# A change to a kernel

A Trainium2 kernel in raw Bass. Each change is traced through the code before it is run; then its result is given, and at the end why.

## The inputs

The reference program's inputs, by name, type and shape:

~~~text
x: float32 [32, 64, 512]
ctx_4096: float32 [32, 64, 512]
pos_BxS2: int32 [32, 64]
mask_BxSxS2_ik0: int32 [32, 64, 64]
L0_xattn_Wq: float32 [512, 4096]
L0_xattn_Wk: float32 [512, 1024]
L0_xattn_Wv: float32 [512, 1024]
L0_xattn_Wo: float32 [4096, 512]
L0_ffn_kernel: float32 [512, 512]
L0_ffn_bias: float32 [512]
~~~

## The kernel

This version passes the check below. Parts that the changes do not touch are left out, as marked.

~~~python
from contextlib import ExitStack
import numpy as np
import concourse.bass as bass
from concourse import mybir
F32 = mybir.dt.float32
F32R = mybir.dt.float32r
BF16 = mybir.dt.bfloat16
FP16 = mybir.dt.float16
I32 = mybir.dt.int32
U32 = mybir.dt.uint32
U8 = mybir.dt.uint8
ALU = mybir.AluOpType
ACT = mybir.ActivationFunctionType
AX = mybir.AxisListType
HALVES = 2
GROUPS = 8
CHUNKS = 2
STEPS = HALVES * GROUPS * CHUNKS
PAIRS = 4 * STEPS
HALF = 8 * GROUPS
RAW = 4
WO_RING = 6
PROJ = 3
SCALE = float(1.0 / np.sqrt(np.float32(128.0)))
FIRST = -4
class Queue:
    def __init__(self, sem):
        self.sem, self.count, self.items = sem, 0, []
    def add(self, made, fn, *waits):
        self.items.append((fn, waits, made))
class Program:
    def __init__(self):
        self.at = {}
        self.prod = {}
    def done_by(self, queue, name):
        queue.count += 1
        assert name not in self.at, name
        self.at[name] = (queue.sem, queue.count)
# ... lines 39 to 51 left out
def group_of(step):
    return (step // CHUNKS) % GROUPS
def build(nc, x, ctxT, pos, mask, wq, wk, wv, wo, fkT, fbias, table, eye, out):
    ctx = ExitStack()
    with ctx:
        def sb(name, shape, dt):
            return ctx.enter_context(nc.sbuf_tensor(name, shape, dt))
        def pb(name, shape):
            return ctx.enter_context(nc.psum_tensor(name, shape, F32))
        def sem(name):
            return ctx.enter_context(nc.semaphore(name))
        XH, XL = sb("XH", [128, 4, 1024], F32R), sb("XL", [128, 4, 1024], F32R)
        CH, CL = sb("CH", [128, 4, 1024], F32R), sb("CL", [128, 4, 1024], F32R)
        acc = sb("acc", [128, 8, 512], F32)
        COS, SIN = sb("COS", [128, 1024], F32), sb("SIN", [128, 1024], F32)
        qT = sb("qT", [128, 2, 8, 4, 64], F32)
        kT = sb("kT", [128, 2, 512], F32)
        VS, PS = sb("VS", [128, 2, 8, 256], F32R), sb("PS", [128, 2, 256], F32R)
        ROWS = slice(0, 64), slice(64, 128)
        QH, QL = sb("QH", [128, 4, 4, 128], F32R), sb("QL", [128, 4, 4, 128], F32R)
        KH, KL = sb("KH", [128, 4, 128], F32R), sb("KL", [128, 4, 128], F32R)
        UH, UL = sb("UH", [128, 4, 256], F32R), sb("UL", [128, 4, 256], F32R)
        OH, OL = sb("OH", [128, WO_RING, 512], F32R), sb("OL", [128, WO_RING, 512], F32R)
        raw = sb("raw", [128, RAW, 512], F32)
        AH, AL = sb("AH", [128, 2, 4, 128], F32R), sb("AL", [128, 2, 4, 128], F32R)
        t2 = sb("t2", [128, 512], F32)
        PL = sb("PL", [128, 256], F32R)
        sm = sb("sm", [128, 2, 256], F32)
        ident = sb("ident", [128, 128], F32)
        mk = sb("mk", [128, 8, 128], U8)
        W4 = sb("W4", [128, 4, 512], BF16)
        F = sb("F", [128, 1024], FP16)
        FH, FL = (F[:, 512 * i:512 * i + 512].rearrange("p (k t) -> p k t", k=4) for i in range(2))
        tiny = sb("tiny", [128, 76], F32)
        st6, mv0, ve0, rs0 = tiny[:, 0:6], tiny[:, 6:8], tiny[:, 8:9], tiny[:, 9:10]
        mhalf, neg = tiny[:, 10:11], tiny[:, 11:12]
        nmx, rsum, rinv = tiny[:, 12:16], tiny[:, 16:20], tiny[:, 20:24]
        idx = tiny[:, 28:44]
        amax, pw = tiny[:, 44:60], tiny[:, 60:76]
        proj = pb("proj", [128, PROJ, 512])
        pS = pb("pS", [128, 512])
        pT = pb("pT", [128, 512])
        pV = pb("pV", [128, 2, 512])
        pO = pb("pO", [128, 512])
        P = Program()
        pe, act, dve, pool, sp = (Queue(sem("s_" + n)) for n in ("pe", "act", "dve", "pool", "sp"))
        names = {id(pe): "pe"}
        def add(queue, made, fn, *waits):
            if made is not None:
                P.done_by(queue, made)
            queue.add(made, fn, *waits)
        def dma(queue, name, dst, src, slot_sem, count, *waits):
            P.at[name] = (slot_sem, count)
            P.prod[(id(queue), len(queue.items))] = [name]
            queue.add(None, lambda e: (e.dma_start(dst, src).then_inc(slot_sem, 16), None)[1], *waits)
        s_fk = sem("s_fk")
        s_eye, s_pos = sem("s_eye"), sem("s_pos")
# ... lines 109 to 111 left out
        s_cs = [sem(f"s_cs{j}") for j in range(8)]
        dma(sp, "POS", idx.bitcast(I32), pos, s_pos, 16)
        dma(sp, "X0", acc[:, 0, :], x[0], s_acc[0], 16)
        dma(sp, "EYE", ident[:, :], eye, s_eye, 16)
        for j in range(1, 4):
            dma(sp, f"X{j}", acc[:, j, :], x[j], s_acc[j], 16)
        add(dve, "MHALF", lambda e: e.memset(mhalf, -0.5))
        add(dve, "NEG", lambda e: e.memset(neg, -1.0e9))
        pf, pn = amax, pw
        add(dve, "IX1", lambda e: e.tensor_copy(pf, idx.bitcast(I32)), "POS")
        add(dve, "IX2", lambda e: e.tensor_scalar(pn, pf, 0.0, 512.0, ALU.is_lt, ALU.mult), "IX1")
        add(dve, "IX3", lambda e: e.tensor_tensor(pf, pf, pn, ALU.add), "IX2")
        add(dve, "IX4", lambda e: e.tensor_scalar(pn, pf, 0.0, 511.0, ALU.max, ALU.min), "IX3")
        add(dve, "IDX", lambda e: e.tensor_copy(idx.bitcast(U32), pn), "IX4")
        ring = {"n": 0, "free": [None] * RAW, "sem": [0] * RAW, "gather": [0] * 8}
        def hold(result=None):
            place = ring["n"] % RAW
            ring["n"] += 1
            free = ring["free"][place]
            assert free != "taken", "the ring comes round before the place is released"
            ring["free"][place] = result or "taken"
            return place, free
        def take(name, loads, result=None):
            place, free = hold(result)
            for i, (dst, src) in enumerate(loads(raw[:, place, :])):
                ring["sem"][place] += 16
                dma(sp, f"{name}.{i}" if i + 1 < len(loads(raw[:, place, :])) else name, dst, src,
                    s_raw[place], ring["sem"][place], free)
            return place
        def release(place, result):
            ring["free"][place] = result
        banks = {"n": 0, "free": [None] * PROJ}
        def bank():
            b = banks["n"] % PROJ
            banks["n"] += 1
            return b, banks["free"][b]
        def bank_free(b, result):
            banks["free"][b] = result
        t2_free = {"by": None}
        scores_free = {"by": None}
        def split(name, hi, lo, src, view, free, on_dve=False):
            place = take(name + ".raw", lambda r: [(view(r), src)])
            r = view(raw[:, place, :])
            add(act, name + ".hi", lambda e: e.copy(hi, r), name + ".raw", *free)
            add(dve if on_dve else pool, name, lambda e: e.tensor_tensor(lo, r, hi.bitcast(F32), ALU.subtract),
                name + ".hi")
            release(place, name)
        k4 = lambda r: r.rearrange("p (k d) -> p k d", k=4)
        def w_q(G, h):
            g = G % GROUPS
            split(f"WQ{G}.{h}", QH[:, h], QL[:, h], wq[4 * g + h], k4, [f"QP{4 * (2 * G - 1) + h}"] if G else [])
        def w_k(G):
            split(f"WK{G}", KH[:, :, :], KL[:, :, :], wk[G % GROUPS], k4, [f"KP{2 * G - 1}"] if G else [])
        def w_v(G):
            E = G - G % 2
            c = slice(128 * (G % 2), 128 * (G % 2) + 128)
            split(f"WV{G}", UH[:, :, c], UL[:, :, c], wv[G % GROUPS], k4, [f"VP{2 * E - 3}.3"] if E else [])
        def w_o(G, h):
            J = 4 * G + h
            r = J % WO_RING
            free = [f"OP{8 * ((J - WO_RING) // 4) + 7}"] if J >= WO_RING else []
            split(f"WO{G}.{h}", OH[:, r], OL[:, r], wo[4 * (G % GROUPS) + h], lambda v: v, free)
        def c_tile(s, t):
            T = 8 * (s // 16) + 4 * (s % 2) + t
            c = slice(512 * (s % 2) + 128 * t, 512 * (s % 2) + 128 * t + 128)
            free = [f"KP{s - 2}", f"VP{s - 4}.3"] if s >= 16 else []
            split(f"C{s}.{t}", CH[:, :, c], CL[:, :, c], ctxT[T], k4, free, s < 2)
        def place_of(tag):
            if tag in ("LN0", "LN1", "LN2", "LN3"):
                T = int(tag[2:])
                return amax[:, 2 * T:2 * T + 2], amax[:, 8 + T:9 + T], amax[:, 12 + T:13 + T]
            return mv0, ve0, rs0
        def statistics(tag, src, factor, *waits):
            mv, ve, rs = place_of(tag)
            add(dve, tag + ".st", lambda e: e.bn_stats(st6, src), *waits)
            add(dve, tag + ".mv", lambda e: e.bn_aggr(mv, st6), tag + ".st")
            add(dve, tag + ".ve", lambda e: e.tensor_scalar(ve, mv[:, 1:2], 1e-5, 1.0 / factor ** 2, ALU.add, ALU.mult),
                tag + ".mv")
            add(pool, tag + ".rs", lambda e: e.tensor_tensor(rs, ve, mhalf, ALU.pow), tag + ".ve", "MHALF")
        def normalise(tag, dst, src, free):
            mv, ve, rs = place_of(tag)
            add(dve, tag + ".xn", lambda e: e.tensor_scalar(dst, src, mv[:, 0:1], rs, ALU.subtract, ALU.mult),
                tag + ".rs", free)
        def turn(tag, src, n, made_by):
            b, free = bank()
            def go(e):
                for k in range(n):
                    i = e.transpose(proj[:, b, 128 * k:128 * k + 128], src[:, 128 * k:128 * k + 128], ident[:, :])
                return i
            add(pe, tag, go, made_by, free, "EYE")
            return b, proj[:, b, 0:128 * n].rearrange("p (k t) -> p k t", k=n)
        def x_tile(s, t):
            j = 4 * (s % 2) + t
            T = 8 * (s // 16) + j
            if s < 16:
                src, here = acc[:, j, :], f"X{T}"
                if T < 6:
                    dst, free = (qT[:, 0] if T < 4 else qT[:, 1]).rearrange("p a h t -> p (a h t)"), None
# ... lines 210 to 229 left out
        def gather(T):
            if T < 8:
                free = None
                dst = (sm[:, T] if T < 2 else t2[:, 256 * T - 512:256 * T - 256]) if T < 4 else (
                    qT[:, 1].rearrange("p a h t -> p (a h t)")[:, 256 * T - 1024:256 * T - 768])
            else:
                dst = F[:, 512 * (T % 2):512 * (T % 2) + 512].bitcast(F32)
                free = "Q7.T" if T < 10 else f"CT{T - 2}"
            ring["gather"][T % 8] += 16
            s_g = s_cs[T % 8]
            P.at[f"CS{T}"] = (s_g, ring["gather"][T % 8])
            P.prod[(id(pool), len(pool.items))] = [f"CS{T}"]
            pool.add(None, lambda e: (e.indirect_dma_start(
                out=dst, out_offset=None, in_=table,
                in_offset=bass.IndirectOffsetOnAxis(ap=idx[:, T:T + 1].bitcast(U32), axis=0)
            ).then_inc(s_g, 16), None)[1], free, "IDX")
            gathered[T] = dst
        gathered = {}
        def rope_tile(s, t):
            j = 4 * (s % 2) + t
            T = 8 * (s // 16) + j
            src = gathered[T]
            where = (pS, pT, pO, pV[:, 0])[T] if T < 4 else pS
            v = where[:, 256:512].rearrange("p (k t) -> p k t", k=2)
            def go(e):
                for k in range(2):
                    i = e.transpose(v[:, k], src[:, 128 * k:128 * k + 128], ident[:, :])
                return i
            add(pe, f"CT{T}", go, f"CS{T}", scores_free["by"] if T >= 4 else None, "EYE")
            c = slice(128 * j, 128 * j + 128)
            free = [f"QR{4 * (s - 2) + 3}.t", f"KR{s - 2}.t"] if s >= 16 else []
            add(act, f"COS{T}", lambda e: e.copy(COS[:, c], v[:, 0, :]), f"CT{T}", *free)
            add(act, f"SIN{T}", lambda e: e.copy(SIN[:, c], v[:, 1, :]), f"CT{T}")
            scores_free["by"] = f"SIN{T}"
        def mask_pair(half, j):
            m = HALF * half + j
            p = 8 * half + j
            place = take(f"MR{m}", lambda r: [
                (r[64 * i:64 * i + 64, 0:128].rearrange("q (b k) -> q b k", b=2).bitcast(I32),
                 mask[2 * p:2 * p + 2].rearrange("b q k -> q b k")) for i in range(2)])
            free = [f"SM{m - 8}"] if half else []
            add(dve, f"MK{m}", lambda e: e.tensor_scalar(mk[:, j, :], raw[:, place, 0:128].bitcast(I32), 0.0, None,
                                                         ALU.is_equal), f"MR{m}", *free)
            release(place, f"MK{m}")
        def three(e, dst, left, right, first=True, last=True):
            n = len(left)
            for k in range(n):
                (lh, ll), (rh, rl) = left[k], right[k]
                e.matmul(dst, lh, rh, start=first and k == 0, stop=False)
                e.matmul(dst, lh, rl, start=False, stop=False)
                i = e.matmul(dst, ll, rh, start=False, stop=last and k == n - 1)
            return i
        def rotate(tag, b, dst, j0, free):
            c = slice(512 * j0, 512 * j0 + 512)
            src = proj[:, b, :]
            add(dve, tag + ".c", lambda e: e.tensor_tensor(
                dst, src.rearrange("p (a t) -> p a t", t=64), COS[:, c].rearrange("p (a t) -> p a t", t=64), ALU.mult),
                *free)
            add(dve, None, lambda e: e.tensor_tensor(t2[0:64, :], src[64:128], SIN[64:128, c], ALU.mult),
                t2_free["by"])
            add(dve, tag + ".t", lambda e: e.tensor_tensor(t2[64:128, :], src[0:64], SIN[0:64, c], ALU.mult))
            bank_free(b, tag + ".t")
            add(pool, tag, lambda e: e.tensor_tensor(
                dst, dst, t2[:, :].rearrange("p (a t) -> p a t", t=64), ALU.add), tag + ".c", tag + ".t")
            t2_free["by"] = tag
        def tiles(s):
            return [8 * (s // 16) + 4 * (s % 2) + t for t in range(4)]
        def project_q(n):
            s, h = n // 4, n % 4
            G = s // 2
            b, free = bank()
            c = slice(512 * (s % 2), 512 * (s % 2) + 512)
            waits = [f"WQ{G}.{h}", free] + ([f"XL{T}" for T in tiles(s)] if h == 0 and s % 16 < 2 else [])
            add(pe, f"QP{n}", lambda e: three(e, proj[:, b, :], [(QH[:, h, k], QL[:, h, k]) for k in range(4)],
                                              [(XH[:, k, c], XL[:, k, c]) for k in range(4)]), *waits)
            need = [f"QP{n}"] + ([f"QK{4 * (s - 2) + 3}"] if s >= 2 else [])
            need += [f"SIN{T}" for T in tiles(s)] if h == 0 and s % 16 < 2 else []
            need += ["CT7", "XT5"] if s == 1 else ["XT3", "CT3"] if s == 0 else []
            rotate(f"QR{n}", b, qT[:, s % 2, :, h, :], s % 2, need)
        def project_k(s):
            G = s // 2
            b, free = bank()
            c = slice(512 * (s % 2), 512 * (s % 2) + 512)
            waits = [f"WK{G}", free] + ([f"C{s}.{t}" for t in range(4)] if s % 16 < 2 else [])
            add(pe, f"KP{s}", lambda e: three(e, proj[:, b, :], [(KH[:, k], KL[:, k]) for k in range(4)],
                                              [(CH[:, k, c], CL[:, k, c]) for k in range(4)]), *waits)
            need = [f"KP{s}"] + ([f"QK{4 * (s - 2) + 3}"] if s >= 2 else [])
            rotate(f"KR{s}", b, kT[:, s % 2, :].rearrange("p (a t) -> p a t", t=64), s % 2, need)
        def project_v(s, t):
            G = s // 2
            b, free = bank()
            j = 4 * (s % 2) + t
            c = slice(128 * j, 128 * j + 128)
            waits = [f"WV{G}", f"WV{G + 1}", f"C{s - s % 16 + s % 2}.{t}", free]
            add(pe, f"VP{s}.{t}", lambda e: three(e, proj[:, b, 0:256], [(CH[:, k, c], CL[:, k, c]) for k in range(4)],
                                                  [(UH[:, k, :], UL[:, k, :]) for k in range(4)]), *waits)
            free = [f"PV{4 * (s - 2) + t}"] if s >= 2 else []
            for i in range(2):
                add(act, f"VH{s}.{t}.{i}", lambda e, i=i: e.copy(VS[ROWS[i], i, j, :], proj[ROWS[i], b, 0:256]),
                    f"VP{s}.{t}", *free)
            for i in range(2):
                add(dve, f"VL{s}.{t}" if i else None, lambda e, i=i: e.tensor_tensor(
                    VS[ROWS[1 - i], i, j, :], proj[ROWS[i], b, 0:256], VS[ROWS[i], i, j, :].bitcast(F32),
                    ALU.subtract), f"VH{s}.{t}.{i}")
            bank_free(b, f"VL{s}.{t}")
        def scores(m):
            s, p = m // 4, m % 4
            def go(e):
                for hp in range(2):
                    for b in range(2):
                        i = e.matmul(pS[:, 128 * hp + 64 * b:128 * hp + 64 * b + 64],
                                     qT[:, s % 2, 2 * p + b, 2 * hp:2 * hp + 2, :].rearrange("p h t -> p (h t)"),
                                     kT[:, s % 2, 128 * p + 64 * b:128 * p + 64 * b + 64], start=True, stop=True)
                return i
            add(pe, f"QK{m}", go, f"QR{4 * s + 3}", f"KR{s}", scores_free["by"])
            scores_free["by"] = f"SC{m}"
            v = sm[:, m % 2, :]
            add(act, f"SC{m}", lambda e: e.mul(v, pS[:, 0:256], SCALE), f"QK{m}", f"PT{m - 2}" if m >= 2 else None)
        def soft_max(m):
            v = sm[:, m % 2, :]
            v4 = v.rearrange("p (a k) -> p a k", a=4)
            j = m % 8
            add(dve, f"SM{m}", lambda e: e.copy_predicated(
                v.rearrange("p (h k) -> p h k", h=2), mk[:, j:j + 1, :].broadcast_to([128, 2, 128]),
                neg.unsqueeze(2).broadcast_to([128, 2, 128])), f"SC{m}", "NEG", f"MK{m - m % HALF + j}")
            add(dve, f"MX{m}", lambda e: e.tensor_reduce(nmx, v4, AX.X, ALU.max, negate=True), f"SM{m}")
        def exponent(m):
            v4 = sm[:, m % 2, :].rearrange("p (a k) -> p a k", a=4)
            for a in range(4):
                add(act, f"EX{m}" if a == 3 else None, lambda e, a=a: e.activation(
                    v4[:, a], v4[:, a], ACT.Exp, bias=nmx[:, a:a + 1], accum_out=rsum[:, a:a + 1]), f"MX{m}",
                    f"RI{m - 1}" if m else None)
        def divide(m):
            v4 = sm[:, m % 2, :].rearrange("p (a k) -> p a k", a=4)
            add(dve, f"RI{m}", lambda e: e.reciprocal(rinv, rsum), f"EX{m}")
            add(dve, f"PN{m}", lambda e: e.tensor_tensor(v4, v4, rinv.unsqueeze(2).broadcast_to([128, 4, 64]),
                                                         ALU.mult), f"RI{m}")
        def turn_p(m):
            def go(e):
                for hp in range(2):
                    i = e.transpose(pT[:, 128 * hp:128 * hp + 128], sm[:, m % 2, 128 * hp:128 * hp + 128], ident[:, :])
                return i
            add(pe, f"PT{m}", go, f"PN{m}", *([f"PL{m - 1}", f"PX{m - 1}"] if m else []))
        def turned_p(m):
            for i in range(2):
                add(act, f"PH{m}.{i}", lambda e, i=i: e.copy(PS[ROWS[i], i, :], pT[ROWS[i], 0:256]), f"PT{m}",
                    f"PV{m - 1}" if m else None)
        def turned_px(m):
            for i in range(2):
                add(act, f"PX{m}" if i else None, lambda e, i=i: e.copy(
                    PS[ROWS[1 - i], i, :], PS[ROWS[i], i, :].bitcast(F32)), f"PH{m}.{i}")
        def turned_pl(m):
            for i in range(2):
                add(dve, f"PL{m}" if i else None, lambda e, i=i: e.tensor_tensor(
                    PL[ROWS[i], :], pT[ROWS[i], 0:256], PS[ROWS[i], i, :].bitcast(F32),
                    ALU.subtract), f"PH{m}.{i}")
        def values(m):
            s, p = m // 4, m % 4
            G = s // 2
            j = 4 * (s % 2) + p
            c = slice(128 * (G % 2), 128 * (G % 2) + 128)
            sv = s - 2 * (G % 2)
            def go(e):
                for b in range(2):
                    r = ROWS[b]
                    e.matmul(pV[:, b, 0:256], VS[:, b, j, c], PS[:, b, :], start=True, stop=False)
                    i = e.matmul(pV[:, b, 0:256], VS[r, b, j, c], PL[r, :], start=False, stop=True)
                return i
            add(pe, f"PV{m}", go, f"PL{m}", f"PX{m}", f"VL{sv}.{p}", f"AL{m - 1}" if m else None)
        def attended(m):
            d = AH[:, m % 2].rearrange("p h (b t) -> p b h t", b=2)
            v = pV[:, :, 0:256].rearrange("p b (h t) -> p b h t", h=4)
            add(act, f"AH{m}", lambda e: e.copy(d, v), f"PV{m}", f"OP{m - 2}" if m >= 2 else None)
        def attended_l(m):
            d = AH[:, m % 2].rearrange("p h (b t) -> p b h t", b=2).bitcast(F32)
            o = AL[:, m % 2].rearrange("p h (b t) -> p b h t", b=2)
            v = pV[:, :, 0:256].rearrange("p b (h t) -> p b h t", h=4)
            add(dve, f"AL{m}", lambda e: e.tensor_tensor(o, v, d, ALU.subtract), f"AH{m}")
        def project_o(m):
            G = m // 8
            rs_ = [(4 * G + h) % WO_RING for h in range(4)]
            if m % 8 == 0:
                def high(e, h):
                    for a in (AH, AL):
                        e.matmul(pO[:, :], a[:, m % 2, h], OH[:, rs_[h]], start=h == 0 and a is AH, stop=False)
                def low(e, h):
                    return e.matmul(pO[:, :], AH[:, m % 2, h], OL[:, rs_[h]], start=False, stop=h == 3)
# ... lines 417 to 423 left out
        def accumulate(m):
            j = m % 8
            T = 8 * (m // HALF) + j
            first = m % HALF < 8
            add(dve, f"AC{m}", lambda e: e.tensor_tensor(acc[:, j, :], pO[:, :], acc[:, j, :], ALU.add), f"OP{m}",
                f"X{T}" if first else f"AC{m - 8}", f"LN{T}.xn" if first and T < 8 else None)
        def ffn_tile(m):
            j = m % 8
            here, free = hold(f"FT{m}")
            dst = raw[:, here, :]
            statistics(f"LF{m}", acc[:, j, :], 1024.0, f"AC{m}")
            yield
            normalise(f"LF{m}", dst, acc[:, j, :], free)
            place = take(f"FC{m}", lambda r: [(r, fbias)])
            add(pool, f"FB{m}", lambda e: e.tensor_tensor(acc[:, j, :], acc[:, j, :], raw[:, place, :], ALU.add),
                f"LF{m}.xn", f"FC{m}")
            release(place, f"FB{m}")
            yield
            b, v = turn(f"FT{m}", dst, 4, f"LF{m}.xn")
            prev = m - 1 if m % 8 else m - HALF + 7
            add(act, f"FH{m}", lambda e: e.copy(FH[:, :, :], v), f"FT{m}", f"FM{prev}" if prev >= 56 else "CT15")
            add(dve, f"FL{m}", lambda e: e.tensor_tensor(FL[:, :, :], v, FH[:, :, :], ALU.subtract), f"FH{m}")
            bank_free(b, f"FL{m}")
            yield
        def ffn(m):
            j = m % 8
            T = 8 * (m // HALF) + j
            b, free = bank()
            def go(e):
                for k in range(4):
                    e.matmul(proj[:, b, :], FH[:, k], W4[:, k], start=k == 0, stop=False)
                    i = e.matmul(proj[:, b, :], FL[:, k], W4[:, k], start=False, stop=k == 3)
                return i
# ... lines 457 to 460 left out
        A, B = (F[:, 512 * i:512 * i + 512].bitcast(F32) for i in range(2))
        last_quant = {"by": None, "load": None}
        def quantise(i):
# ... lines 464 to 497 left out
            add(dve, t + "B", lambda e: e.scalar_tensor_tensor(
                B.bitcast(U32), raw[:, place, 0:256].bitcast(U32), 0x80000000, A.bitcast(U32),
                ALU.bitwise_and, ALU.bitwise_or), f"{t}18", f"FS{i}")
            release(place, t + "B")
            last_quant["load"] = t + "B"
            yield
            yield
            yield
            b, v = turn(t + "T", B, 2, t + "B")
            add(act, f"W4.{i}", lambda e: e.copy(W4[:, 2 * (i % 2):2 * (i % 2) + 2, c], v), t + "T")
            bank_free(b, f"W4.{i}")
            last_quant["by"] = t + "T"
            yield
        def load_x(half, j):
            T = 8 * half + j
            waits = [f"OUT{T - 8}"] if half else []
            dma(sp, f"X{T}", acc[:, j, :], x[T], s_acc[j], 16 * (half + 1), *waits)
        jobs = {}
        def at(slot, *job):
            jobs.setdefault(max(slot, FIRST), []).append(job)
        for G in range(HALVES * GROUPS):
            for h in range(0 if G else 1, 3):
                at(8 * G - 3 + h, w_q, G, h)
            at(8 * G - 1, w_k, G)
            at(8 * G + 1, w_q, G, 3)
            if G % 2 == 0:
                at(8 * G + 1, w_v, G)
                at(8 * G + 2, w_v, G + 1)
            at(8 * G + 3, w_o, G, 0)
            at(8 * G + 4, w_o, G, 1)
            at(8 * G + 8, w_o, G, 2)
            at(8 * G + 8, w_o, G, 3)
        for half in range(HALVES):
            s = 16 * half
            for t in range(4):
                at(4 * (s - 1) + t if half else (-2, -1, 0, 0)[t], c_tile, s, t)
                at(4 * s + t - (1 if half else 0) + (0 if half else 1), c_tile, s + 1, t)
            for j in range(8):
                at(4 * s + 1 + j if not half else 4 * s - 2 + j, mask_pair, half, j)
        end = PAIRS + 13
        x_slots = {-2: 4, -1: 5, 0: 6, 1: 7}
        x_slots.update({HALF - 4 + t: 8 + t for t in range(8)})
        weights = (None for i in range(8) for _ in quantise(i))
        rope_slots = {t: (4 + t,) for t in range(4)}
        rope_slots.update({HALF - 4 + t: (8 + t,) for t in range(8)})
        ffn_slots = {HALF + 4 + t: HALF - 8 + t for t in range(8)}
        ffn_slots.update({PAIRS + 2 + t: PAIRS - 8 + t for t in range(8)})
        def turn_rope(T):
            rope_tile(16 * (T // 8) + T % 8 // 4, T % 4)
            if 8 <= T < 14:
                gather(T + 2)
        first = [x_tile(0, t) for t in range(4)]
        for t in range(4):
            gather(t)
            next(first[t])
        for t in range(4):
            next(first[t])
        for t in range(4):
            next(first[t])
            if t == 0:
                w_q(0, 0)
        for t in range(4):
            rope_tile(0, t)
        for n in range(FIRST, end):
            m = n - 5
            if 0 <= n - 9 < PAIRS:
                accumulate(n - 9)
            staged = []
            if n in ffn_slots:
                staged.append(ffn_tile(ffn_slots[n]))
            if n in x_slots:
                T = x_slots[n]
                staged.append(x_tile(16 * (T // 8) + T % 8 // 4, T % 4))
            assert len(staged) < 2
            if staged:
                next(staged[0])
            early = jobs.get(n, [])
            for job in [q for q in early if q[0] is w_o and q[2] >= 2]:
                job[0](*job[1:])
            if 0 <= n < PAIRS:
                project_q(n)
            if 0 <= m < PAIRS:
                scores(m)
                soft_max(m)
            for tile in staged:
                next(tile)
            if 0 <= m - 1 < PAIRS:
                turn_p(m - 1)
                turned_p(m - 1)
                turned_pl(m - 1)
            if 0 <= m < PAIRS:
                exponent(m)
                divide(m)
            if 0 <= m - 1 < PAIRS:
                turned_px(m - 1)
            if 0 <= m - 2 < PAIRS:
                values(m - 2)
                attended(m - 2)
                attended_l(m - 2)
            for job in [q for q in early if not (q[0] is w_o and q[2] >= 2)]:
                job[0](*job[1:])
            if n < 0:
                gather(n + 8)
            if n == HALF - 5:
                gather(8)
                gather(9)
            if n in rope_slots:
                turn_rope(rope_slots[n][0])
            if 0 <= n < PAIRS and n % 4 == 1:
                project_k(n // 4)
            s, t = (n - 3) // 4, (n - 3) % 4
            if 0 <= s < STEPS and group_of(s) % 2 == 0:
                project_v(s, t)
            if n >= 10:
                for _ in range(3):
                    next(weights, None)
            if n - 1 in ffn_slots:
                ffn(ffn_slots[n - 1])
            if len(rope_slots.get(n, ())) > 1:
                turn_rope(rope_slots[n][1])
            if n in x_slots and x_slots[n] % 4 == 3 and len(staged) == 1:
                next(staged.pop())
            if 0 <= n - 8 < PAIRS:
                project_o(n - 8)
            for tile in staged:
                next(tile)
            if n == FIRST:
                for j in range(4, 8):
# ... lines 626 to 628 left out
        for T in (8 * (HALVES - 1) + j for j in range(8)):
# ... lines 630 to 632 left out
        def _(eng):
            P.issue(sp, eng)
        @block.tensor
        def _(eng):
            P.issue(pe, eng)
        @block.scalar
        def _(eng):
            P.issue(act, eng)
        @block.vector
        def _(eng):
            P.issue(dve, eng)
        @block.gpsimd
        def _(eng):
            P.issue(pool, eng)
def rope_table():
    inv = (np.float32(1.0) / np.float32(10000.0) ** (np.arange(0, 128, 2, dtype=np.float32) / np.float32(128)))
    f = np.arange(512, dtype=np.float32)[:, None] * inv.astype(np.float32)[None, :]
    c, s = np.cos(f), np.sin(f)
    return np.ascontiguousarray(np.concatenate([c, c, s, -s], axis=1).astype(np.float32))
def kernel(x, ctx_4096, pos_BxS2, mask_BxSxS2_ik0, L0_xattn_Wq, L0_xattn_Wk, L0_xattn_Wv, L0_xattn_Wo,
# ... lines 653 to 672 left out
    aps = [nc.dram_tensor(n, a.shape, mybir.dt.from_np(a.dtype), kind="ExternalInput").ap() for n, a in arrays.items()]
    out = nc.dram_tensor("out", (16, 128, 512), F32, kind="ExternalOutput").ap()
# ... lines 675 to 678 left out
~~~

## The check

Each version is built for the chip and then run in the instruction-level simulator with its race detector on. The run must end, and the outputs must be finite and agree with the reference within bounds. A version can fail by a data race, a semaphore race, a deadlock, NaN or inf, wrong values, a read of memory that it has not written, or a refusal by the build. The simulator fills memory that was never written with NaN and refuses most reads of bytes that still belong to an earlier tile.

## Change 1, to the kernel above

~~~diff
--- before.py
+++ after.py
@@ -82,12 +82,19 @@
         W4 = sb("W4", [128, 4, 512], BF16)
         F = sb("F", [128, 1024], FP16)
         FH, FL = (F[:, 512 * i:512 * i + 512].rearrange("p (k t) -> p k t", k=4) for i in range(2))
-        tiny = sb("tiny", [128, 76], F32)
+        th = sb("th", [128, 512], FP16)
+        tiny = sb("tiny", [128, 80], F32)
         st6, mv0, ve0, rs0 = tiny[:, 0:6], tiny[:, 6:8], tiny[:, 8:9], tiny[:, 9:10]
         mhalf, neg = tiny[:, 10:11], tiny[:, 11:12]
-        nmx, rsum, rinv = tiny[:, 12:16], tiny[:, 16:20], tiny[:, 20:24]
+        nmx, rsum, ssq, cq = tiny[:, 12:16], tiny[:, 16:20], tiny[:, 20:24], tiny[:, 24:28]
         idx = tiny[:, 28:44]
         amax, pw = tiny[:, 44:60], tiny[:, 60:76]
+        kw, kc, ck = tiny[:, 28:29], tiny[:, 29:31], tiny[:, 31:32]
+        u, uq, ssc = tiny[:, 52:56], tiny[:, 56:60], tiny[:, 68:76]
+        one, v1, ssk, ik = tiny[:, 76:77], tiny[:, 77:78], tiny[:, 78:79], tiny[:, 79:80]
+        q16 = qT[:].rearrange("p s a h t -> p (s a h t)").bitcast(FP16).rearrange(
+            "p (s a h t two) -> p s a h t two", s=2, a=8, h=4, two=2)
+        k16 = kT[:].rearrange("p s t -> p (s t)").bitcast(FP16).rearrange("p (s t two) -> p s t two", s=2, two=2)
         proj = pb("proj", [128, PROJ, 512])
         pS = pb("pS", [128, 512])
         pT = pb("pT", [128, 512])
@@ -116,6 +123,7 @@
         for j in range(1, 4):
             dma(sp, f"X{j}", acc[:, j, :], x[j], s_acc[j], 16)
         add(dve, "MHALF", lambda e: e.memset(mhalf, -0.5))
+        add(dve, "ONE", lambda e: e.memset(one, 1.0))
         add(dve, "NEG", lambda e: e.memset(neg, -1.0e9))
         pf, pn = amax, pw
         add(dve, "IX1", lambda e: e.tensor_copy(pf, idx.bitcast(I32)), "POS")
@@ -149,19 +157,24 @@
             banks["free"][b] = result
         t2_free = {"by": None}
         scores_free = {"by": None}
-        def split(name, hi, lo, src, view, free, on_dve=False):
+        turned = {"by": None}
+        def split(name, hi, lo, src, view, free, on_dve=False, squares=None, *squares_free):
             place = take(name + ".raw", lambda r: [(view(r), src)])
             r = view(raw[:, place, :])
             add(act, name + ".hi", lambda e: e.copy(hi, r), name + ".raw", *free)
+            if squares is not None:
+                add(act, name + ".sq", lambda e: e.activation(lo, r, ACT.Square, accum_out=squares), *squares_free)
             add(dve if on_dve else pool, name, lambda e: e.tensor_tensor(lo, r, hi.bitcast(F32), ALU.subtract),
-                name + ".hi")
+                name + ".sq" if squares is not None else name + ".hi")
             release(place, name)
         k4 = lambda r: r.rearrange("p (k d) -> p k d", k=4)
         def w_q(G, h):
             g = G % GROUPS
-            split(f"WQ{G}.{h}", QH[:, h], QL[:, h], wq[4 * g + h], k4, [f"QP{4 * (2 * G - 1) + h}"] if G else [])
+            split(f"WQ{G}.{h}", QH[:, h], QL[:, h], wq[4 * g + h], k4, [f"QP{4 * (2 * G - 1) + h}"] if G else [],
+                  False, ssq[:, h:h + 1], f"NQ{G - 1}.{h}.s" if G else None)
         def w_k(G):
-            split(f"WK{G}", KH[:, :, :], KL[:, :, :], wk[G % GROUPS], k4, [f"KP{2 * G - 1}"] if G else [])
+            split(f"WK{G}", KH[:, :, :], KL[:, :, :], wk[G % GROUPS], k4, [f"KP{2 * G - 1}"] if G else [],
+                  False, ssk, f"NK{G - 1}.s" if G else "LN3.xn")
         def w_v(G):
             E = G - G % 2
             c = slice(128 * (G % 2), 128 * (G % 2) + 128)
@@ -175,7 +188,58 @@
             T = 8 * (s // 16) + 4 * (s % 2) + t
             c = slice(512 * (s % 2) + 128 * t, 512 * (s % 2) + 128 * t + 128)
             free = [f"KP{s - 2}", f"VP{s - 4}.3"] if s >= 16 else []
-            split(f"C{s}.{t}", CH[:, :, c], CL[:, :, c], ctxT[T], k4, free, s < 2)
+            split(f"C{s}.{t}", CH[:, :, c], CL[:, :, c], ctxT[T], k4, free, s < 2,
+                  ssc[:, 4 * (s % 2) + t:4 * (s % 2) + t + 1], f"NC{s - 16}.s" if s >= 16 else "LN3.xn")
+        def norm_q(G, h):
+            return f"NQ{G}.{h}", ssq[:, h:h + 1], 60000.0 / 32.0, cq[:, h:h + 1], [f"WQ{G}.{h}.sq"]
+        def norm_k(G):
+            return f"NK{G}", ssk, 200.0, kw, [f"WK{G}.sq"]
+        def norm_c(s):
+            return (f"NC{s}", ssc[:, 4 * (s % 2):4 * (s % 2) + 4], 200.0, kc[:, s % 2:s % 2 + 1],
+                    [f"C{s}.{t}.sq" for t in range(4)])
+        def add_up(these):
+            free = scores_free["by"]
+            for i, (tag, sums, target, scale, made_by) in enumerate(these):
+                add(pe, tag + ".s", lambda e, i=i, sums=sums: e.matmul(
+                    pS[:, 256 + 8 * i:256 + 8 * i + sums.shape[-1]], one.broadcast_to([128, 128]), sums, start=True,
+                    stop=True), free, "ONE", *made_by)
+            scores_free["by"] = these[-1][0] + ".v"
+            yield
+            for i, (tag, sums, target, scale, made_by) in enumerate(these):
+                add(dve, tag + ".v", lambda e, i=i, sums=sums, scale=scale: e.tensor_reduce(
+                    scale, pS[:, 256 + 8 * i:256 + 8 * i + sums.shape[-1]], AX.X, ALU.add), these[-1][0] + ".s",
+                    None if tag[1] == "Q" else "CS7")
+            for tag, sums, target, scale, made_by in these:
+                add(dve, tag + ".w", lambda e, scale=scale, target=target: e.tensor_scalar(
+                    scale, scale, 1e-30, 1.0 / target ** 2, ALU.max, ALU.mult), tag + ".v")
+                add(pool, tag + ".p", lambda e, scale=scale: e.tensor_tensor(scale, scale, mhalf, ALU.pow), tag + ".w",
+                    "MHALF")
+            yield
+            for tag, sums, target, scale, made_by in these:
+                add(dve, tag, lambda e, scale=scale: e.tensor_scalar(scale.bitcast(I32), scale.bitcast(I32), 0x7F800000,
+                                                                     None, ALU.bitwise_and), tag + ".p")
+                if tag[1] == "Q":
+                    undo_q(*(int(i) for i in tag[2:].split(".")))
+            yield
+        def undo_q(G, h):
+            c = slice(2 * (G % 2) + h // 2, 2 * (G % 2) + h // 2 + 1)
+            rows = ROWS[h % 2]
+            add(dve, f"UI{G}.{h}", lambda e: e.tensor_scalar(
+                uq[rows, c].bitcast(I32), cq[rows, h:h + 1].bitcast(I32), -1.0, float(0x7F000000), ALU.mult, ALU.add),
+                f"NQ{G}.{h}")
+            add(dve, f"UQ{G}.{h}", lambda e: e.tensor_scalar(uq[rows, c], uq[rows, c], SCALE, None, ALU.mult),
+                f"UI{G}.{h}")
+        def scale_k(s):
+            sc = s if s % 16 < 2 else s - s % 16 + s % 2
+            add(dve, f"CK{s}", lambda e: e.tensor_tensor(ck, kw, kc[:, s % 2:s % 2 + 1], ALU.mult), f"NK{s // 2}",
+                f"NC{sc}")
+            add(dve, f"IK{s}", lambda e: e.tensor_scalar(ik.bitcast(I32), ck.bitcast(I32), -1.0, float(0x7F000000),
+                                                         ALU.mult, ALU.add), f"CK{s}")
+        def undo(s):
+            G = s // 2
+            add(dve, f"U{s}", lambda e: e.tensor_scalar(
+                u[:, 2 * (s % 2):2 * (s % 2) + 2], uq[:, 2 * (G % 2):2 * (G % 2) + 2], ik, None, ALU.mult), f"IK{s}",
+                *[f"UQ{G}.{h}" for h in range(4)])
         def place_of(tag):
             if tag in ("LN0", "LN1", "LN2", "LN3"):
                 T = int(tag[2:])
@@ -261,6 +325,8 @@
             add(act, f"COS{T}", lambda e: e.copy(COS[:, c], v[:, 0, :]), f"CT{T}", *free)
             add(act, f"SIN{T}", lambda e: e.copy(SIN[:, c], v[:, 1, :]), f"CT{T}")
             scores_free["by"] = f"SIN{T}"
+            if T == 1:
+                turned["by"] = f"SIN{T}"
         def mask_pair(half, j):
             m = HALF * half + j
             p = 8 * half + j
@@ -279,19 +345,30 @@
                 e.matmul(dst, lh, rl, start=False, stop=False)
                 i = e.matmul(dst, ll, rh, start=False, stop=last and k == n - 1)
             return i
-        def rotate(tag, b, dst, j0, free):
+        def rotate(tag, b, dst, c16, j0, scale, free):
             c = slice(512 * j0, 512 * j0 + 512)
             src = proj[:, b, :]
-            add(dve, tag + ".c", lambda e: e.tensor_tensor(
-                dst, src.rearrange("p (a t) -> p a t", t=64), COS[:, c].rearrange("p (a t) -> p a t", t=64), ALU.mult),
-                *free)
-            add(dve, None, lambda e: e.tensor_tensor(t2[0:64, :], src[64:128], SIN[64:128, c], ALU.mult),
-                t2_free["by"])
-            add(dve, tag + ".t", lambda e: e.tensor_tensor(t2[64:128, :], src[0:64], SIN[0:64, c], ALU.mult))
+            at3 = lambda a: a.rearrange("p (a t) -> p a t", t=64)
+            add(dve, tag + ".c", lambda e: e.scalar_tensor_tensor(dst, at3(src), scale, at3(COS[:, c]), ALU.mult,
+                                                                  ALU.mult), *free)
+            add(dve, None, lambda e: e.scalar_tensor_tensor(t2[0:64, :], src[64:128], scale[64:128], SIN[64:128, c],
+                                                            ALU.mult, ALU.mult), t2_free["by"])
+            add(dve, tag + ".t", lambda e: e.scalar_tensor_tensor(t2[64:128, :], src[0:64], scale[0:64],
+                                                                  SIN[0:64, c], ALU.mult, ALU.mult))
             bank_free(b, tag + ".t")
-            add(pool, tag, lambda e: e.tensor_tensor(
-                dst, dst, t2[:, :].rearrange("p (a t) -> p a t", t=64), ALU.add), tag + ".c", tag + ".t")
-            t2_free["by"] = tag
+            add(pool, tag + ".a", lambda e: e.tensor_tensor(dst, dst, at3(t2[:, :]), ALU.add), tag + ".c", tag + ".t")
+            t2_free["by"] = tag + ".a"
+            pending.append((tag, dst, c16))
+        pending = []
+        th_free = {"by": None}
+        def finish():
+            for tag, dst, c16 in pending:
+                h3 = th[:, :].rearrange("p (a t) -> p a t", t=64)
+                add(act, tag + ".h", lambda e: e.copy(h3, dst), tag + ".a", tag + ".t", th_free["by"])
+                add(pool, tag + ".l", lambda e: e.tensor_tensor(c16[..., 1], dst, h3, ALU.subtract), tag + ".h")
+                add(act, tag, lambda e: e.copy(c16[..., 0], h3), tag + ".l")
+                th_free["by"] = tag
+            pending.clear()
         def tiles(s):
             return [8 * (s // 16) + 4 * (s % 2) + t for t in range(4)]
         def project_q(n):
@@ -305,7 +382,8 @@
             need = [f"QP{n}"] + ([f"QK{4 * (s - 2) + 3}"] if s >= 2 else [])
             need += [f"SIN{T}" for T in tiles(s)] if h == 0 and s % 16 < 2 else []
             need += ["CT7", "XT5"] if s == 1 else ["XT3", "CT3"] if s == 0 else []
-            rotate(f"QR{n}", b, qT[:, s % 2, :, h, :], s % 2, need)
+            need += [f"NQ{G}.{h}"]
+            rotate(f"QR{n}", b, qT[:, s % 2, :, h, :], q16[:, s % 2, :, h], s % 2, cq[:, h:h + 1], need)
         def project_k(s):
             G = s // 2
             b, free = bank()
@@ -314,7 +392,9 @@
             add(pe, f"KP{s}", lambda e: three(e, proj[:, b, :], [(KH[:, k], KL[:, k]) for k in range(4)],
                                               [(CH[:, k, c], CL[:, k, c]) for k in range(4)]), *waits)
             need = [f"KP{s}"] + ([f"QK{4 * (s - 2) + 3}"] if s >= 2 else [])
-            rotate(f"KR{s}", b, kT[:, s % 2, :].rearrange("p (a t) -> p a t", t=64), s % 2, need)
+            scale_k(s)
+            rotate(f"KR{s}", b, kT[:, s % 2, :].rearrange("p (a t) -> p a t", t=64),
+                   k16[:, s % 2].rearrange("p (a t) two -> p a t two", t=64), s % 2, ck, need + [f"CK{s}"])
         def project_v(s, t):
             G = s // 2
             b, free = bank()
@@ -337,14 +417,22 @@
             def go(e):
                 for hp in range(2):
                     for b in range(2):
-                        i = e.matmul(pS[:, 128 * hp + 64 * b:128 * hp + 64 * b + 64],
-                                     qT[:, s % 2, 2 * p + b, 2 * hp:2 * hp + 2, :].rearrange("p h t -> p (h t)"),
-                                     kT[:, s % 2, 128 * p + 64 * b:128 * p + 64 * b + 64], start=True, stop=True)
+                        d = pS[:, 128 * hp + 64 * b:128 * hp + 64 * b + 64]
+                        q = [q16[:, s % 2, 2 * p + b, 2 * hp:2 * hp + 2, :, i].rearrange("p h t -> p (h t)")
+                             for i in range(2)]
+                        k = [k16[:, s % 2, 128 * p + 64 * b:128 * p + 64 * b + 64, i] for i in range(2)]
+                        e.matmul(d, q[0], k[0], start=True, stop=False)
+                        e.matmul(d, q[0], k[1], start=False, stop=False)
+                        i = e.matmul(d, q[1], k[0], start=False, stop=True)
                 return i
             add(pe, f"QK{m}", go, f"QR{4 * s + 3}", f"KR{s}", scores_free["by"])
             scores_free["by"] = f"SC{m}"
             v = sm[:, m % 2, :]
-            add(act, f"SC{m}", lambda e: e.mul(v, pS[:, 0:256], SCALE), f"QK{m}", f"PT{m - 2}" if m >= 2 else None)
+            for hp in range(2):
+                c = slice(128 * hp, 128 * hp + 128)
+                add(act, f"SC{m}" if hp else None, lambda e, c=c, hp=hp: e.mul(
+                    v[:, c], pS[:, c], u[:, 2 * (s % 2) + hp:2 * (s % 2) + hp + 1]), f"QK{m}", f"U{s}",
+                    f"PT{m - 2}" if m >= 2 else None)
         def soft_max(m):
             v = sm[:, m % 2, :]
             v4 = v.rearrange("p (a k) -> p a k", a=4)
@@ -361,15 +449,16 @@
                     f"RI{m - 1}" if m else None)
         def divide(m):
             v4 = sm[:, m % 2, :].rearrange("p (a k) -> p a k", a=4)
-            add(dve, f"RI{m}", lambda e: e.reciprocal(rinv, rsum), f"EX{m}")
-            add(dve, f"PN{m}", lambda e: e.tensor_tensor(v4, v4, rinv.unsqueeze(2).broadcast_to([128, 4, 64]),
+            add(dve, f"RI{m}", lambda e: e.reciprocal(rsum, rsum), f"EX{m}")
+            add(dve, f"PN{m}", lambda e: e.tensor_tensor(v4, v4, rsum.unsqueeze(2).broadcast_to([128, 4, 64]),
                                                          ALU.mult), f"RI{m}")
         def turn_p(m):
             def go(e):
                 for hp in range(2):
                     i = e.transpose(pT[:, 128 * hp:128 * hp + 128], sm[:, m % 2, 128 * hp:128 * hp + 128], ident[:, :])
                 return i
-            add(pe, f"PT{m}", go, f"PN{m}", *([f"PL{m - 1}", f"PX{m - 1}"] if m else []))
+            add(pe, f"PT{m}", go, f"PN{m}", turned["by"], *([f"PL{m - 1}", f"PX{m - 1}"] if m else []))
+            turned["by"] = f"PL{m}"
         def turned_p(m):
             for i in range(2):
                 add(act, f"PH{m}.{i}", lambda e, i=i: e.copy(PS[ROWS[i], i, :], pT[ROWS[i], 0:256]), f"PT{m}",
@@ -527,11 +616,18 @@
             at(8 * G + 4, w_o, G, 1)
             at(8 * G + 8, w_o, G, 2)
             at(8 * G + 8, w_o, G, 3)
+        norms = {}
+        for G in range(HALVES * GROUPS):
+            for h, slot in enumerate((-2, -1, 0, 2)):
+                norms.setdefault(8 * G + slot, []).append(norm_q(G, h))
+            norms.setdefault(8 * G, []).append(norm_k(G))
+        for s in (0, 1, 16, 17):
+            norms.setdefault(4 * s, []).append(norm_c(s))
         for half in range(HALVES):
             s = 16 * half
             for t in range(4):
-                at(4 * (s - 1) + t if half else (-2, -1, 0, 0)[t], c_tile, s, t)
-                at(4 * s + t - (1 if half else 0) + (0 if half else 1), c_tile, s + 1, t)
+                at(4 * (s - 1) + t if half else (-2, -2, -1, -1)[t], c_tile, s, t)
+                at(4 * s + t - 1 if half else (1, 2, 3, 3)[t], c_tile, s + 1, t)
             for j in range(8):
                 at(4 * s + 1 + j if not half else 4 * s - 2 + j, mask_pair, half, j)
         end = PAIRS + 13
@@ -558,10 +654,15 @@
                 w_q(0, 0)
         for t in range(4):
             rope_tile(0, t)
+        adding = []
         for n in range(FIRST, end):
             m = n - 5
             if 0 <= n - 9 < PAIRS:
                 accumulate(n - 9)
+            if n % 4 == 1 and 5 <= n and n // 4 <= STEPS:
+                undo(n // 4 - 1)
+            if adding and n - 1 not in rope_slots:
+                next(adding[0])
             staged = []
             if n in ffn_slots:
                 staged.append(ffn_tile(ffn_slots[n]))
@@ -574,6 +675,8 @@
             early = jobs.get(n, [])
             for job in [q for q in early if q[0] is w_o and q[2] >= 2]:
                 job[0](*job[1:])
+            if adding:
+                next(adding.pop())
             if 0 <= n < PAIRS:
                 project_q(n)
             if 0 <= m < PAIRS:
@@ -585,15 +688,21 @@
                 turn_p(m - 1)
                 turned_p(m - 1)
                 turned_pl(m - 1)
-            if 0 <= m < PAIRS:
-                exponent(m)
-                divide(m)
-            if 0 <= m - 1 < PAIRS:
-                turned_px(m - 1)
             if 0 <= m - 2 < PAIRS:
                 values(m - 2)
                 attended(m - 2)
                 attended_l(m - 2)
+            if 0 <= m < PAIRS:
+                exponent(m)
+                divide(m)
+            finish()
+            if 0 <= m - 1 < PAIRS:
+                turned_px(m - 1)
+            if n in norms:
+                adding.append(add_up(norms[n]))
+                next(adding[0])
+                if n in rope_slots:
+                    next(adding[0])
             for job in [q for q in early if not (q[0] is w_o and q[2] >= 2)]:
                 job[0](*job[1:])
             if n < 0:
~~~

### Trace

1. The hunks in order.
   - SBUF: `th` (FP16, 1 KiB) is added. `tiny` grows to 80 columns, with `ssq, cq` at 20:28, `kw, kc, ck` at 28:32 over `idx`, `u, uq` at 52:60 over `amax`, and `ssc` at 68:76 over `pw`. `q16, k16` are FP16 views of `qT, kT`.
   - `ONE` memset; `split` gains a Square with accumulator.
   - New `norm_*`, `add_up` (bank `pS`, columns from 256), `undo_q`, `scale_k`, `undo`.
   - `turned` orders `pT`; `rotate` scales by a pointer scalar; `finish` packs FP16 halves.
   - `scores` uses three FP16 products, and `SC` becomes two halves scaled by `u`.
   - `divide` works in place on `rsum`.
   - Job slots move, and the loop order of `values`, `exponent` and `turned_px` changes.

2. Space in bytes. X and C take 65536, `acc` 16384, COS/SIN 8192, `qT` 16384, `kT` 4096, VS 16384, PS 2048, Q 16384, K 4096, U 8192, O 24576, `raw` 8192, A 8192, `t2` 2048, PL 1024, `sm` 2048, `ident` 512, `mk` 1024, W4 4096 and F 2048. That is 211456. With `th` 1024 and `tiny` 320 the total is 212800. The Trainium skill's SBUF page gives about 208 KiB usable, which is 212992. It fits narrowly, on the printed allocations.

3. Is `lo` written too early by `.sq`? ACT issues `.hi` with `*free` first, and `.sq` follows on the same strict-FIFO engine. The subtraction waits for `name + ".sq"`, and its own name releases `raw`. Each accumulator column is guarded: WQ{G}.{h}.sq waits for `NQ{G - 1}.{h}.s`, WK for `NK{G - 1}.s`, C16/C17 for `NC0.s`/`NC1.s`. Closed.

4. `kw`, `kc` and `ck` overwrite idx columns 0 to 3. Could gathers 0 to 3 still be reading them? CT0 to CT3 waited on PE for CS0 to CS3, and NK0.s comes later on PE. `NK0.v` waits for a `.s` count above theirs, and for "CS7". Gathers 8 to 15 use columns 36 to 43. `CK0` follows at n=1. Closed by the `.s` wait.

5. `u, uq` lie on LN0 to LN3's `ve, rs`. UI0.0 waits for NQ0.0, whose DVE count is above LN3.xn's, so these were consumed. `ssc` waits for "LN3.xn". Part of `quantise` is left out, so its use of `amax` and `pw` columns 8:16 cannot be read.

6. Slots by hand.
   - WQ0.0 is in the preamble, summed at n=-2; WQ0.1 at -2, summed at -1; WQ0.2 and WK0 at -1, summed at 0. C0 tiles go at -2,-2,-1,-1, with NC0 at 0. C1 goes at 1,2,3,3, with NC1 at 4. WQ0.3 goes at 1, summed at 2.
   - At n=0 `rope_slots` contains 0, so `.v` is issued at once; at n=1 that stage is skipped and the final stage runs before `project_q(1)`. NQ0.3 finishes at n=3 before `project_q(3)`.
   - G=8: sums at 62, 63, 64 and 66 fall in rope slots. C16 ends at 63 and C17 at 66, with sums at 64 and 68. CK16 is issued at 65 and CK17 at 69, after their NC.
   - Last: n=129 runs `undo(31)` before `scores(124)`.
   No name is awaited before it can be produced.

7. `pS` bank conflicts. `.s` waits for `scores_free` (SC, SIN or the earlier `.v`), and then sets it to the last `.v`. The next QK or CT waits for that, and every `.v` waits for the last `.s`. PE, DVE and ACT therefore take turns on the bank. `start=True` clears bits over the bank, but no group is open: each QK triple finishes before the next begins. Closed.

8. Reuse of scale columns. `cq[:, 0]` is rewritten at 8G-1 (62 in the rope case), and its last reader QR is at 8G-4. `cq[:, 3]` is rewritten at 8G+3, after n=8G-1. `kw` is rewritten at 8G+9, and CK{2G+1} ran at 8G+5. `ik` is read by U{s} at the start of n=4s+5, and IK{s+1} comes later in that trip. `u[:, 2*(s%2)]` is rewritten after SM{4s-5} had waited for SC. Same-engine read-after-write pairs (CK to IK, IK to U, UI to UQ) carry named waits. Closed.

9. `rsum` in place: can EX{m} overwrite it while PN{m-1} reads? EX{m} names `RI{m - 1}`, which precedes PN, so that wait is too weak alone. It also waits for MX{m}. DVE holds RI{m-1}, PN{m-1}, then SM{m}, MX{m}, each incrementing one semaphore, so MX{m}'s count includes PN{m-1}. Closed by `f"MX{m}"`.

10. `finish`: `.h` waits for `.a`, `.t` and the earlier tag, which guards `th`. `.l` on Pool reads `dst` and writes the upper half of each same 4-byte element. Then ACT, after `.l`, writes `c16[..., 0]`. Each write falls in the element just read, so no later element is damaged. KR is finished at n=4s+2, before QK at 4s+5. Overwriting waits for QK of step s-2.

11. Legality. `scalar_tensor_tensor` has one PSUM tensor, one SBUF tensor and an fp32 pointer scalar; partition starts 64:128 match between `scale` and SIN. Pool touches only SBUF. `e.mul` takes a pointer `u`; an ACTIVATE scale may be a `[128,1]` operand by the Trainium skill's ScalarE page. The score operands are both FP16, stepped by two, with fp32 output.

12. Values. The masked result is a power of two. `0x7F000000` minus its bits has at most eight significant bits, so fp32 arithmetic is exact and gives the reciprocal. Rows: head h uses `ROWS[h % 2]` and column `h // 2`, matching "(h t)" on pS partitions. U combines `uq` (with SCALE) and `ik`, undoing `cq` and `ck`. Bounds: q 1875·22.6·√2 is about 60000 and k 40000·√2 is about 56600, both under FP16's 65504. Hi and lo keep about 22 bits.

13. Moved blocks: PV{m-2} waits for PL and PX from the preceding trip; AH{m-2} then precedes EX{m}. PH{m-1} needs PV{m-2}, which on PE follows PT{m-1} and needs nothing later. PX after `finish` waits for PH and, behind `finish`, for Pool and DVE work queued earlier. PT0 gains SIN1. No cycle.

14. Every traced suspicion closes. The riskiest new access is EX{m}'s write to `rsum`, closed by the wait on `MX{m}`; the tightest margin is that of SBUF. The unseen `quantise` columns leave some doubt. The forecast is a pass.

Verdict before the run: it passes the check (chance of passing: 77 in 100).

### Result

The version failed with a data race.

~~~text
RaceCondition: Single-core race (core 0)
READ(qT) without proper synchronization with prior op WRITE(qT) which is DVE instruction #87, but this READ is only synchronized with DVE instructions through #85.
Prior Instruction I-12040 : DVE TensorScalarPtr wait:S[s_pe]>=23 out=[dt.float32@qT_set+128:[[4096, 128], [256, 8], [1, 64]]] in=[dt.float32@proj_set+1024:[[1536, 128], [1, 512]], dt.float32@tiny_set+26:[[80, 128], [1, 1]], dt.float32@COS_set:[[1024, 128], [1, 512]]] op0=AluOpType.mult reverse0=False op1=AluOpType.mult reverse1=False apply_transpose=False is_tensor_scalar_addr=False is_scalar_tensor_tensor=True is_tensor_tensor_scan=False negate_second_output=False  update:S[s_dve]++1
Current Instruction I-8252 : ACT TensorCopy wait:S[s_act]>=37 out=[dt.float16@th_set:[[512, 128], [1, 512]]] in=[dt.float32@qT_set+128:[[4096, 128], [256, 8], [1, 64]]]  update:S[s_act]++1
~~~

## Trying a fix

The message says that an ACT copy into `th` reads `qT_set+128` before DVE #87, which writes it, is covered. #87 scales by `tiny_set+26`, which is `cq[:, 2]`, so it is QR2.c. Trip 1 appends QR1, finishes it, then `project_k(0)` appends KR0 after `finish`. Trip 2 appends QR2, so one `finish` handles two entries. Its three lambdas read `dst` and `c16` from the loop when `P.issue` runs them, after the loop has ended. KR0.h therefore has KR0's waits but QR2's `dst`; KR0.l and KR0 also go to QR2's halves, leaving `kT` unpacked. A repair can bind each entry's views when its lambda is made, as `add_up` does. More waits would hide the race but leave `kT` wrong. The other printed loop lambdas already bind what varies.

~~~diff
--- before.py
+++ after.py
@@ -365,7 +365,8 @@
             for tag, dst, c16 in pending:
                 h3 = th[:, :].rearrange("p (a t) -> p a t", t=64)
-                add(act, tag + ".h", lambda e: e.copy(h3, dst), tag + ".a", tag + ".t", th_free["by"])
-                add(pool, tag + ".l", lambda e: e.tensor_tensor(c16[..., 1], dst, h3, ALU.subtract), tag + ".h")
-                add(act, tag, lambda e: e.copy(c16[..., 0], h3), tag + ".l")
+                add(act, tag + ".h", lambda e, h3=h3, dst=dst: e.copy(h3, dst), tag + ".a", tag + ".t", th_free["by"])
+                add(pool, tag + ".l", lambda e, h3=h3, dst=dst, c16=c16: e.tensor_tensor(
+                    c16[..., 1], dst, h3, ALU.subtract), tag + ".h")
+                add(act, tag, lambda e, h3=h3, c16=c16: e.copy(c16[..., 0], h3), tag + ".l")
                 th_free["by"] = tag
             pending.clear()
~~~

Each entry now copies, subtracts and packs its own tensor, under waits that were already written for that tensor. KR0.h reads `kT` after KR0.a, and QR2.h reads `qT` after QR2.a. The patch adds no instruction, byte or count, so the order of events stays as traced. The remaining risk is a fault that this early race hid, such as the left-out columns that `quantise` uses, or the numerical bounds of the FP16 scores. That doubt is modest. Chance of passing: 88 in 100.

The patched version passed the check.

The run confirms that the bindings cure the race and that the outputs agree; it was not made on a chip. The patched version keeps every wait and instruction, and gives up no overlap and no part of the change. The three `h3=h3` defaults were not needed, since `h3` is the same view of `th` on each pass; only `dst=dst` and `c16=c16` change what is accessed, and no run tested them one by one.

## Why change 1 failed

The deciding rule is Python's late binding, visible in the code: `Queue.add` only stores `fn`, and a stored lambda looks a name up when called. Before the change `rotate` queued its lambdas itself, so each call kept its own `dst`. A chip would be harmed too: `k16` is never packed, and the scores read fp32 bytes as FP16 (not run).

The trace in hindsight. Step 10 went wrong. It tested `.h`, `.l` and the final copy as though each used its own `dst` and `c16`: "Each write falls in the element just read". It also said "KR is finished at n=4s+2" without counting what `pending` holds then. Two entries are there at every n=4s+2 up to n=126, KR{s} and QR{4s+2}.

The code showed the trap: `self.items.append((fn, waits, made))` defers the call, and other loops bind with `lambda e, i=i`, `a=a` or `c=c, hp=hp`, whereas `finish()` binds nothing. Step 10's reading holds only for a trip with one entry. On a trip with two, the second entry's own `.h` and `.l` also read halves already packed as FP16, as fp32.

Step 14's "Every traced suspicion closes" falls with it. The space sum in step 2 recounts to 212800 bytes, and the slot counts in step 6 hold. Those in step 8 hold outside the rope slots; there `cq[:, 3]` and `kw` are rewritten one trip earlier than it says, at n=66 and n=64, still after their last readers at 63 and 61.

To carry over. When a change adds a loop that queues lambdas to be called later, check that each name which varies between passes is bound for its own entry, as a default or through a function call as in `undo_q`, or that the loop can never hold two entries; count the entries on the trip where two producers meet.
